# A change to a kernel

A Trainium2 kernel in raw Bass. Each change is traced through the code before it is run; then its result is given, and at the end why.

## The inputs

From the reference program:

~~~python
kernel_name = 'mk_seq_postln_d2_jaxref_r8_95e276'
~~~

The reference program's inputs, by name, type and shape:

~~~text
L0_attn_x: float32 [4, 512, 128]
L0_attn_ln_g: float32 [128]
L0_attn_ln_b: float32 [128]
L0_attn_W_h: float32 [128, 512]
L0_attn_b_h: float32 [512]
L0_attn_W_qk: float32 [128, 128]
L0_attn_b_qk: float32 [128]
L0_attn_os_gamma: float32 [4, 128]
L0_attn_os_beta: float32 [4, 128]
L0_attn_rel_emb: float32 [32, 1]
L0_attn_W_out: float32 [256, 128]
L0_attn_b_out: float32 [128]
L0_ffn_Wg: float32 [128, 8]
L0_ffn_We: float32 [8, 128, 128]
L1_attn_w_qkv: float32 [384, 128]
L1_attn_wq_map: float32 [8, 8]
L1_attn_bq_map: float32 [8]
L1_attn_wk_map: float32 [8, 8]
L1_attn_bk_map: float32 [8]
L1_attn_w_out: float32 [128, 128]
L1_ffn_bn_gamma: float32 [128]
L1_ffn_bn_beta: float32 [128]
L1_ffn_w_q: float32 [2048, 128]
L1_ffn_keys_p: float32 [8, 32, 2, 128]
L1_ffn_down: float32 [8192, 128]
L1_ffn_up: float32 [8192, 128]
~~~

## The kernel

This version passes the check below. Parts that the changes do not touch are left out, as marked.

~~~python
from contextlib import ExitStack
import numpy as np
import concourse.bass as bass
from concourse import mybir
ALU = mybir.AluOpType
ACT = mybir.ActivationFunctionType
X = mybir.AxisListType.X
F32 = mybir.dt.float32
BF16 = mybir.dt.bfloat16
F16 = mybir.dt.float16
U32 = mybir.dt.uint32
P = 128
EPS = 1e-5
MASKED = -1e30
FEAT_SCALE, SCORE_SCALE = 2.0 ** 12, 2.0 ** 14
WEIGHT_SCALE = 4096.0
class Sem:
    def __init__(self, handle, per=1, start=0):
        self.h, self.per, self.start, self.seen = handle, per, start, 0
    def at(self, b, k):
        return b * self.per + (k + self.start)
def wait(eng, s, b, k=None):
    eng.wait_ge(s.h, s.at(b, s.per if k is None else k))
def wait_last(eng, s, b):
    assert s.start
    eng.wait_ge(s.h, s.at(b, 0))
# ... lines 27 to 35 left out
def bucket_runs(group):
    row = [bucket_of(m - (group - 1)) for m in range(2 * group - 1)]
    runs, i = [], 0
    while i < len(row):
        j = i + 1
        step = row[j] - row[i] if j < len(row) and row[j] - row[i] in (0, 1) else 0
# ... lines 42 to 46 left out
def build(nc, x, ln_g, ln_b, W_h, b_h, W_qk, b_qk, os_gamma, os_beta, rel_emb, W_out, b_out, Wg, We,
          w_qkv, wq_map, bq_map, wk_map, bk_map, w_out, bn_gamma, bn_beta, w_q, keys_p, down, up, out):
    B, N, D = x.shape
    HID = W_h.shape[1] // 2
    EC = HID // P
    GROUP = 32
    T = N // P
    E = Wg.shape[1]
    HEADS, HD = D // wq_map.shape[0], wq_map.shape[0]
    QUADS = HEADS // 4
    NH, NK, _, KD = keys_p.shape
    K = 8
    SETS = 2 * NH
    EH = NK * NK // P
    PAIRS = T // 2
    ctx = ExitStack()
    with ctx:
        def sb(name, shape, dt=F32):
            return ctx.enter_context(nc.sbuf_tensor(name, shape, dt))
        def sem(name, per=1):
            s = Sem(ctx.enter_context(nc.semaphore(name)), per)
            return s
        psum = ctx.enter_context(nc.psum_tensor("psum", [P, 8, 512], F32))
        bank = [psum[:, i, :] for i in range(8)]
        ident = sb("ident", [P, P])
# ... lines 72 to 75 left out
        minus_half = sb("minus_half", [P, 1])
        same_quad = sb("same_quad", [P, 4])
        iota_e = sb("iota_e", [P, E])
        iota_k = sb("iota_k", [P, K])
        iota_lo = sb("iota_lo", [P, P, 2], F16)
        iota_hi = sb("iota_hi", [P, EH, 2], F16)
# ... lines 82 to 94 left out
        bn_g, bn_b = sb("bn_g", [P, 1]), sb("bn_b", [P, 1])
        upw, down_t = sb("upw", [P, EH, P]), sb("down_t", [P, EH, P])
        keysim = sb("keysim", [P, SETS, NK])
        x3t = sb("x3t", [P, B * N])
        x3 = sb("x3", [P, B * T, P])
        bn_raw = sb("bn_raw", [P, B, 6])
        bn_mv, bn_scale = sb("bn_mv", [P, 2]), sb("bn_scale", [P, 1])
# ... lines 102 to 118 left out
        def bc(ap, shape):
            return ap.broadcast_to(shape)
# ... lines 121 to 126 left out
        with nc.Block() as block:
# ... lines 128 to 199 left out
            def _(dve):
# ... lines 201 to 206 left out
                nc.vector.tensor_copy(iota_lo[:], bc(iota_u[:].unsqueeze(2), [P, P, 2])).then_inc(dset.h, 1)
# ... lines 208 to 211 left out
                for i in range(2):
                    nc.vector.tensor_tensor(maps_bd[:, i], same8[:],
                                            bc(bank[0][:, HD * i:HD * i + HD].unsqueeze(1), [P, HEADS, HD]),
                                            ALU.mult).then_inc(dset.h, 1)
# ... lines 216 to 231 left out
            def _(pe):
# ... lines 233 to 243 left out
                nc.tensor.transpose(bank[2][:, 3 * P:4 * P], wout1[:], ident[:]).then_inc(setup_mm.h, 1)
# ... lines 245 to 262 left out
                nc.tensor.matmul(bank[1][:, 0:GROUP], flip[:], hankel[:], start=True, stop=True).then_inc(setup_mm.h, 1)
        setup_sb.close()
        shared = Shared()
        shared.B, shared.D, shared.E, shared.EC, shared.EH, shared.GROUP = B, D, E, EC, EH, GROUP
        shared.HD, shared.HEADS, shared.HID, shared.K, shared.N, shared.NH = HD, HEADS, HID, K, N, NH
        shared.NK, shared.PAIRS, shared.QUADS, shared.SETS, shared.T, shared.arrived = NK, PAIRS, QUADS, SETS, T, arrived
        shared.b_col, shared.bank, shared.bc, shared.bet, shared.bh_gate, shared.bh_v = b_col, bank, bc, bet, bh_gate, bh_v
        shared.bias_t, shared.bn_b, shared.bn_g, shared.bn_mv, shared.bn_raw, shared.bn_scale = bias_t, bn_b, bn_g, bn_mv, bn_raw, bn_scale
        shared.bout, shared.bqk_col, shared.causal, shared.down_t, shared.dset, shared.g_col = bout, bqk_col, causal, down_t, dset, g_col
        shared.gam, shared.ident, shared.iota_e, shared.iota_hi, shared.iota_k, shared.iota_lo = gam, ident, iota_e, iota_hi, iota_k, iota_lo
        shared.keysim, shared.map_bias, shared.minus_half, shared.out, shared.same_quad, shared.upw = keysim, map_bias, minus_half, out, same_quad, upw
        shared.wcomb, shared.we, shared.wg, shared.wh, shared.wout0, shared.wout1_t = wcomb, we, wg, wh, wout0, wout1_t
# ... lines 275 to 281 stand in the diff
def layer_norm(nc, dve, spare, b, own, stats, mv, rstd, src, dst, tiles, var_ok, rstd_ok, done, ready=None):
    half = tiles // 2
    for i in range(2):
        if ready:
            ready(i)
        q = slice(half * i, half * i + half)
        for u in range(half * i, half * i + half):
            nc.vector.bn_stats(stats[:, u, :], src(u)).then_inc(own.h, 1)
            own.seen += 1
        for u in range(half * i, half * i + half):
            wait_apart(dve, spare, own, own.at(b, own.seen - half + u - half * i + 1))
            ins = nc.vector.bn_aggr(mv[:, u, :], stats[:, u, :])
        ins.then_inc(own.h, 1)
        own.seen += 1
        dve.wait_ge(own.h, own.at(b, own.seen))
        nc.vector.tensor_scalar(rstd[:, q], mv[:, q, 1:2], EPS, None, ALU.add).then_inc(var_ok.h, 1)
        var_ok.seen += 1
    for i in range(2):
        dve.wait_ge(rstd_ok.h, rstd_ok.at(b, var_ok.seen - 1 + i))
        for u in range(half * i, half * i + half):
            nc.vector.tensor_scalar(dst(u), src(u), mv[:, u, 0:1], rstd[:, u, :], ALU.subtract, ALU.mult)\
                .then_inc(done.h, 1)
def layers_loop(nc, v):
    B, N, D, T, E, EC, HID = v.B, v.N, v.D, v.T, v.E, v.EC, v.HID
    HEADS, HD, QUADS, GROUP = v.HEADS, v.HD, v.QUADS, v.GROUP
    bank, psum, ident, bc, arrived = v.bank, v.psum, v.ident, v.bc, v.arrived
    Y_BANK = (2, 6, 0, 4)
    VW = HD + 1
    ctx = ExitStack()
    with ctx:
        def sb(name, shape, dt=F32):
            return ctx.enter_context(nc.sbuf_tensor(name, shape, dt))
        primed = []
        def sem(name, per=1, start=0):
            s = Sem(ctx.enter_context(nc.semaphore(name)), per, start)
            if start:
                primed.append(s)
            return s
# ... lines 320 to 364 left out
        stats, mv, rstd = sb("stats", [P, T, 6]), sb("mv", [P, T, 2]), sb("rstd", [P, T, 1])
        pads, ident16_ok = sem("pads"), sem("ident16_ok")
        xh_ok, xht_mm, normed_ok = sem("xh_ok", T), sem("xht_mm", 1), sem("normed_ok", 1)
# ... lines 368 to 372 left out
        outt_mm, gated_ok, out_mm = sem("outt_mm", EC), sem("gated_ok", EC, 1), sem("out_mm", 1, 1)
# ... lines 374 to 392 left out
        var_ok, rstd_ok = sem("var_ok", 8), sem("rstd_ok", 8)
        spare = sem("spare").h
        own = sem("dve_own", 0)
        own.per = OWN_LAYERS
        pool_own = sem("pool_own", 2)
        with nc.Block() as block:
            @block.gpsimd
            def _(pool):
                for s in primed:
                    pool.sem_inc(s.h, 1)
# ... lines 403 to 406 left out
                def inverse_root(b, k):
                    for i in range(2):
                        q = slice(T // 2 * i, T // 2 * (i + 1))
                        wait(pool, var_ok, b, 2 * k - 1 + i)
                        nc.gpsimd.tensor_tensor(rstd[:, q], rstd[:, q], bc(v.minus_half[:].unsqueeze(1), [P, T // 2, 1]),
                                                ALU.pow).then_inc(rstd_ok.h, 1)
                with pool.Fori(0, B) as b:
                    inverse_root(b, 1)
                    wait_last(pool, x1_ok, b)
                    wait_apart(pool, spare, v.x_in, v.x_in.at(b, 16))
                    xs = v.xall[:, bass.ds(b * T, T), :]
                    nc.gpsimd.tensor_tensor(xres[:], xs, xs, ALU.add).then_inc(xres_ok.h, 1)
# ... lines 419 to 421 left out
                    wait_last(pool, out_mm, b)
                    wait_apart(pool, spare, qk_ok, qk_ok.at(b, 1))
                    for h in (1, 3):
                        nc.gpsimd.tensor_scalar(heads_t[:, h, :], qk_t[:], v.gam[:, h:h + 1], v.bet[:, h:h + 1],
                                                ALU.mult, ALU.add).then_inc(lin_ok.h, 1)
                    for k in (2, 3):
                        inverse_root(b, k)
                    for i in range(2):
                        rows = slice(2 * HEADS * 2 * i, 2 * HEADS * 2 * (i + 1))
                        wait(pool, min_ok, b, i + 1)
                        nc.gpsimd.tensor_tensor(pe_in[:, rows, 1, :], bc(pmin[:, rows].unsqueeze(2), [P, 4 * HEADS, HD]),
                                                pm[:, 2 * i:2 * i + 2].rearrange("p t h d -> p (t h) d"),
                                                ALU.subtract).then_inc(neg_ok.h, 1)
                    wait(pool, v1_ok, b)
                    nc.gpsimd.tensor_tensor(vrest[:].rearrange("p t (h d) -> p t h d", d=HD), values[:],
                                            vparts[:, :, :, 0, 0:HD], ALU.subtract).then_inc(vrest_ok.h, 1)
# ... lines 438 to 532 left out
                def step(ins, plain=False):
                    ins.then_inc(own.h, 1)
                    own.seen += 1
                    if plain:
                        wait_apart(dve, spare, own, own.at(bb, own.seen))
                    else:
                        dve.wait_ge(own.h, own.at(bb, own.seen))
# ... lines 540 to 719 left out
            def _(pe):
# ... lines 721 to 724 left out
                with pe.Fori(0, B) as b:
# ... lines 726 to 731 left out
                    wait(pe, normed_ok, b)
# ... lines 733 to 772 left out
                    ins.then_inc(out_mm.h, 1)
# ... lines 774 to 815 left out
                    def products():
                        wait(pe, v3_ok, b)
                        for u in range(T - 1):
                            for c in range(QUADS):
                                at = 4 * 3 * VW * c
# ... lines 821 to 838 left out
                    def numerators(u):
                        first = True
                        if u:
                            if u == 1:
                                wait(pe, st3_ok, b)
                            for c in range(QUADS):
                                at = 4 * 3 * VW * c
# ... lines 846 to 852 left out
                        for g in range(4):
                            for c in range(QUADS):
                                h, q = 4 * c + g, slice(P * c, P * c + P)
                                at = 3 * VW * h
# ... lines 857 to 871 left out
                    for u in range(T):
                        ins = nc.tensor.transpose(bank[2][:, P * u:P * u + P], y[:, u, :], ident[:])
                    ins.then_inc(yt_mm.h, 1)
                    wait(pe, yt_ok, b)
                    for u in range(T):
                        ins = nc.tensor.matmul(bank[3][:, P * u:P * u + P], yt[:, P * u:P * u + P], v.wout1_t[:],
                                               start=True, stop=True)
                    ins.then_inc(z3_mm.h, 1)
                    for u in range(T):
                        wait(pe, x3_ok, b, u + 1)
                        ins = nc.tensor.transpose(
# ... lines 883 to 1193 stand in the diff
        "L1_attn_w_out", "L1_ffn_bn_gamma", "L1_ffn_bn_beta", "L1_ffn_w_q", "L1_ffn_keys_p", "L1_ffn_down",
        "L1_ffn_up"]
def kernel(**inputs):
    import numpy as _np
    import concourse.bacc as _bacc
    from concourse.bass_utils import run_bass_kernel_spmd as _run
    nc = _bacc.Bacc("TRN2", target_bir_lowering=False, num_devices=1)
    arrays, args = {}, []
    for name in _INS:
        a = _np.ascontiguousarray(inputs[name])
        arrays[f"in_{name}"] = a
        args.append(nc.dram_tensor(f"in_{name}", a.shape, mybir.dt.from_np(a.dtype), kind="ExternalInput").ap())
    shape = inputs["L0_attn_x"].shape
    args.append(nc.dram_tensor("out_0", shape, F32, kind="ExternalOutput").ap())
# ... lines 1208 to 1210 left out
~~~

## The check

Each version is built for the chip and then run in the instruction-level simulator with its race detector on. The run must end, and the outputs must be finite and agree with the reference within bounds. A version can fail by a data race, a semaphore race, a deadlock, NaN or inf, wrong values, a read of memory that it has not written, or a refusal by the build. The simulator fills memory that was never written with NaN and refuses most reads of bytes that still belong to an earlier tile. The race detector takes semaphore waits and drains, with what follows from them, as order. Queue order serves between TensorE's matmuls and transposes, except in the row-tile case below; on another engine it does not order a compute instruction's write after an earlier compute instruction's read, whatever the distance. It also counts as data races, when nothing orders them, two engines on one PSUM bank and 32-partition quadrant, reads included; two matmuls from different row tiles of one tiling mode into one bank and quadrant; and two Pool instructions in which different Q7 cores both read or both write the same 16 partitions, the cores being counted from each operand's start partition. A wait on an engine's compute instruction covers its earlier compute instructions. Most reads of SBUF or PSUM bytes last written under another tensor's name are refused, padding included.

## Change 1, to the kernel above

~~~diff
--- before.py
+++ after.py
@@ -275,7 +275,7 @@
         shared.wqk, shared.x3, shared.x3t, shared.x_in, shared.xall = wqk, x3, x3t, x_in, xall
         shared.psum, shared.map_bias_all = psum, map_bias_all
         layers_loop(nc, shared)
-        peer_loop(nc, shared)
+        peer(nc, shared)
 def wait_apart(eng, spare, s, value):
     eng.wait_ge(s.h, value)
     eng.sem_inc(spare, 1)
@@ -883,311 +883,369 @@
                             bank[4][:, P * u:P * u + P], x3b[:, u, :], ident[:])
                     ins.then_inc(x3t_mm.h, 1)
 OWN_LAYERS = 77
-OWN_PEER = 30
-def peer_loop(nc, v):
-    B, N, T, NH, NK, K, SETS, EH, PAIRS = v.B, v.N, v.T, v.NH, v.NK, v.K, v.SETS, v.EH, v.PAIRS
+def peer(nc, v):
+    B, N, T, NH, NK, K, SETS, EH = v.B, v.N, v.T, v.NH, v.NK, v.K, v.SETS, v.EH
     bank, ident, bc, arrived = v.bank, v.ident, v.bc, v.arrived
     HK = NH * K
     LB = 512 // (2 * EH)
     QB = P // LB
+    TILES = B * T
+    PAIRS = TILES // 2
+    PB = T // 2
+    IN_LO = P // NK
     ctx = ExitStack()
     with ctx:
         def sb(name, shape, dt=F32):
             return ctx.enter_context(nc.sbuf_tensor(name, shape, dt))
-        primed = []
-        def sem(name, per=1, start=0):
-            s = Sem(ctx.enter_context(nc.semaphore(name)), per, start)
-            if start:
-                primed.append(s)
-            return s
-        normed, xn = sb("normed", [P, B * N]), sb("xn", [P, N])
-        keysims = sb("keysims", [P, T, SETS, NK])
-        side, side_i = sb("side", [P, T, SETS, K]), sb("side_i", [P, T, SETS, K], U32)
-        side_f = sb("side_f", [P, T, SETS, K])
+        def sem(name, per=1):
+            return Sem(ctx.enter_context(nc.semaphore(name)), per)
+        bn_inv, bn_shift = sb("bn_inv", [P, 1]), sb("bn_shift", [P, 1])
+        iota_r = sb("iota_r", [P, K, HK], F16)
+        iota_hi4 = sb("iota_hi4", [P, EH, 2], F16)
+        ident_h = sb("ident_h", [P, P], F16)
+        xn = sb("xn", [P, N])
+        keysims = sb("keysims", [P, 4, SETS, NK])
+        side, side_i = sb("side", [P, 4, SETS, K]), sb("side_i", [P, 4, SETS, K], U32)
+        side_f = sb("side_f", [P, 4, 2, K, NH], F16)
         cand = sb("cand", [P, 2, NH, K, K])
-        best, best_i = sb("best", [P, T, NH, K]), sb("best_i", [P, 2, NH, K], U32)
-        rc = sb("rc", [P, 2, 2, HK], U32)
-        eq = sb("eq", [P, 2, SETS, K, K])
-        dec = sb("dec", [P, SETS, K])
-        e_num, lohi = sb("e_num", [P, HK], U32), sb("lohi", [P, T, 2, HK], U32)
-        comp = sb("comp", [P, PAIRS, 3, 2, HK])
-        lh_t = sb("lh_t", [P, 2, P], F16)
-        w_t = sb("w_t", [P, P])
-        w_hi, w_lo = sb("w_hi", [P, P], F16), sb("w_lo", [P, P], F16)
+        best, best_i = sb("best", [P, 2, HK]), sb("best_i", [P, 2, HK], U32)
+        rc, rc16 = sb("rc", [P, 2, 2, HK], U32), sb("rc16", [P, 2, 2, HK], F16)
+        eq = sb("eq", [P, 2, K, 2, HK], F16)
+        weight = sb("weight", [P, 2, HK])
+        sides_t = sb("sides_t", [P, 2, P], F16)
+        w_t, w_hi, w_lo = sb("w_t", [P, P]), sb("w_hi", [P, P], F16), sb("w_lo", [P, P], F16)
+        in_lo, lo_t, hi_t = sb("in_lo", [P, P], F16), sb("lo_t", [P, P], F16), sb("hi_t", [P, P], F16)
         hot_lo = sb("hot_lo", [P, P // 2, P, 2], F16)
         hot_hi = sb("hot_hi", [P, P // 2, EH, 2], F16)
         hot_w = sb("hot_w", [P, 2, P // 2, 2, EH, 2], F16)
-        hid = sb("hid", [P, T, EH, P])
+        hid = sb("hid", [P, 2, T, EH, P])
         mix = sb("mix", [P, 2 * EH, P])
-        z4, o4 = sb("z4", [P, T, P]), sb("o4", [P, T, P])
-        stats, mv, rstd = sb("stats4", [P, T, 6]), sb("mv4", [P, T, 2]), sb("rstd4", [P, T, 1])
-        bn_inv = sb("bn_inv", [P, 1])
-        bn_var, bn_pow, bn_done = sem("bn_var"), sem("bn_pow"), sem("bn_done")
-        zeroed = sem("zeroed")
-        xn_ok, xn_sub, normed_ok = sem("xn_ok", 1), sem("xn_sub"), sem("normed4_ok")
-        ksim_mm, ksim_ok = sem("ksim_mm", T, 1), sem("ksim_ok", T)
-        h_mm, h_ok = sem("h_mm", EH, 1), sem("h_ok", EH)
-        side_ok, cand_ok, best_ok = sem("side_ok", T, 1), sem("cand_ok", T), sem("best_ok", T)
-        lohi_ok, sig_ok, comp_ok = sem("lohi_ok", T), sem("sig_ok", T), sem("comp_ok", T)
-        comp_mm, comp_t_ok = sem("comp_mm", PAIRS, 1), sem("comp_t_ok", PAIRS)
-        side_f_ok, eq_is, eq_ok = sem("side_f_ok", T), sem("eq_is", T), sem("eq_ok", T)
-        hot_ok, g_mm, mix_ok = sem("hot_ok", PAIRS * QB), sem("g_mm", PAIRS * QB, 1), sem("mix_ok", PAIRS * QB, 1)
-        out_mm, z4_ok, o4_ok, stored = sem("out4_mm", T, 1), sem("z4_ok", T, 1), sem("o4_ok", T), sem("stored", 16, 1)
-        var_ok, rstd_ok = sem("var4_ok", 2), sem("rstd4_ok", 2)
-        spare = sem("spare4").h
-        own = sem("dve_own4", OWN_PEER)
+        z4, o4 = sb("z4", [P, 2, 2, P]), sb("o4", [P, 2, 2, P])
+        stats, mv, rstd = sb("stats4", [P, 2, 6]), sb("mv4", [P, 2, 2, 2]), sb("rstd4", [P, 2, 2, 1])
+        bn_var, bn_pow, bn_own, bn_done = sem("bn_var"), sem("bn_pow"), sem("bn_own"), sem("bn_done")
+        tables, ident_ok, zeroed = sem("tables4"), sem("ident_h_ok"), sem("zeroed")
+        xn_ok, ksim_mm, ksim_ok = sem("xn_ok"), sem("ksim_mm"), sem("ksim_ok")
+        h_mm, h_ok = sem("h_mm", EH), sem("h_ok", EH)
+        side_ok, found_ok, side_f_ok = sem("side_ok"), sem("found_ok"), sem("side_f_ok")
+        cand_ok, best_ok, rc_ok, rc16_ok = sem("cand_ok"), sem("best_ok"), sem("rc_ok"), sem("rc16_ok")
+        eq_is, eq_ok, sig_ok = sem("eq_is"), sem("eq_ok"), sem("sig_ok")
+        dec_mm, dec_ok, split_ok = sem("dec_mm"), sem("dec_ok"), sem("split_ok")
+        hot_ok, g_mm, mix_ok = sem("hot_ok", QB), sem("g_mm", QB), sem("mix_ok", QB)
+        out_mm, z4_ok, var_ok, rstd_ok = sem("out4_mm"), sem("z4_ok"), sem("var4_ok"), sem("rstd4_ok")
+        o4_ok, stored = sem("o4_ok"), sem("stored", 16)
+        own = sem("dve_own4", 0)
         with nc.Block() as block:
             @block.sync
             def _(sp):
-                with sp.Fori(0, B) as b:
-                    wait(sp, o4_ok, b)
-                    sp.dma_start(v.out[bass.ds(b, 1), :, :].rearrange("a (t p) d -> p (a t) d", p=P), o4[:])\
-                        .then_inc(stored.h, 16)
-                sp.wait_ge(stored.h, stored.start + 16 * B)
+                for p in range(PAIRS):
+                    wait(sp, o4_ok, p)
+                    sp.dma_start(v.out[p // PB, 2 * P * (p % PB):2 * P * (p % PB + 1), :]
+                                 .rearrange("(t p) d -> p t d", p=P), o4[:, p % 2]).then_inc(stored.h, 16)
+                sp.wait_ge(stored.h, 16 * PAIRS)
             @block.gpsimd
             def _(pool):
-                for s in primed:
-                    pool.sem_inc(s.h, 1)
-                nc.gpsimd.memset(hot_w[:], 0.0).then_inc(zeroed.h, 1)
+                def candidates(u):
+                    wait(pool, side_ok, u)
+                    if u >= 2:
+                        wait(pool, best_ok, u - 2)
+                    nc.gpsimd.tensor_tensor(
+                        cand[:, u % 2], bc(side[:, u % 4, 0:NH, :].unsqueeze(3), [P, NH, K, K]),
+                        bc(side[:, u % 4, NH:SETS, :].unsqueeze(2), [P, NH, K, K]), ALU.add).then_inc(cand_ok.h, 1)
+                def numbers(u):
+                    wait(pool, side_f_ok, u)
+                    wait(pool, eq_is, u)
+                    hit = eq[:, :, :, u % 2].rearrange("p i r (h k) -> p (i r) h k", k=K)
+                    nc.gpsimd.tensor_tensor(
+                        hit, hit, bc(side_f[:, u % 4].rearrange("p i r h -> p (i r) h").unsqueeze(3), [P, 2 * K, NH, K]),
+                        ALU.mult)\
+                        .then_inc(eq_ok.h, 1)
+                def root(p):
+                    wait(pool, var_ok, p)
+                    nc.gpsimd.tensor_tensor(rstd[:, p % 2], rstd[:, p % 2],
+                                            bc(v.minus_half[:].unsqueeze(1), [P, 2, 1]), ALU.pow).then_inc(rstd_ok.h, 1)
                 pool.wait_ge(bn_var.h, 1)
                 nc.gpsimd.tensor_tensor(bn_inv[:], bn_inv[:], v.minus_half[:], ALU.pow).then_inc(bn_pow.h, 1)
-                with pool.Fori(0, B) as b:
-                    for p in range(PAIRS):
-                        for u in (2 * p, 2 * p + 1):
-                            wait(pool, side_ok, b, u + 1)
-                            if p:
-                                wait(pool, best_ok, b, u - 1)
-                            nc.gpsimd.tensor_tensor(
-                                cand[:, u % 2], bc(side[:, u, 0:NH, :].unsqueeze(3), [P, NH, K, K]),
-                                bc(side[:, u, NH:SETS, :].unsqueeze(2), [P, NH, K, K]), ALU.add)\
-                                .then_inc(cand_ok.h, 1)
-                        for u in (2 * p, 2 * p + 1):
-                            wait(pool, side_f_ok, b, u + 1)
-                            wait(pool, eq_is, b, u + 1)
-                            nc.gpsimd.tensor_tensor(
-                                eq[:, u % 2], eq[:, u % 2], bc(side_f[:, u].unsqueeze(2), [P, SETS, K, K]), ALU.mult)\
-                                .then_inc(eq_ok.h, 1)
-                    for i in range(2):
-                        q = slice(T // 2 * i, T // 2 * (i + 1))
-                        wait(pool, var_ok, b, i + 1)
-                        nc.gpsimd.tensor_tensor(rstd[:, q], rstd[:, q], bc(v.minus_half[:].unsqueeze(1), [P, T // 2, 1]),
-                                                ALU.pow).then_inc(rstd_ok.h, 1)
+                nc.gpsimd.memset(hot_w[:], 0.0).then_inc(zeroed.h, 1)
+                for u in (0, 1):
+                    candidates(u)
+                for p in range(-1, PAIRS):
+                    if p + 1 < PAIRS:
+                        for u in (2 * p + 2, 2 * p + 3):
+                            numbers(u)
+                    if p + 2 < PAIRS:
+                        for u in (2 * p + 4, 2 * p + 5):
+                            candidates(u)
+                    if p >= 0:
+                        root(p)
             @block.scalar
             def _(act):
-                act.wait_ge(normed_ok.h, B)
-                with act.Fori(0, B) as b:
-                    wait_last(act, ksim_mm, b)
-                    nc.scalar.copy(xn[:], normed[:, bass.ds(b * N, N)]).then_inc(xn_ok.h, 1)
-                    for u in range(T):
-                        wait(act, ksim_mm, b, u + 1)
-                        wait_last(act, side_ok, b)
-                        nc.scalar.copy(keysims[:, u].rearrange("p s k -> p (s k)"), bank[6 + u % 2][:])\
-                            .then_inc(ksim_ok.h, 1)
-                    wait_last(act, mix_ok, b)
-                    for c in range(EH):
-                        wait(act, h_mm, b, c + 1)
-                        nc.scalar.activation(hid[:, :, c, :], bank[6 + c % 2][:].rearrange("p (t l) -> p t l", t=T),
-                                             ACT.Gelu).then_inc(h_ok.h, 1)
-                    wait_last(act, comp_mm, b)
-                    for p in range(PAIRS):
-                        for u in (2 * p, 2 * p + 1):
-                            wait(act, side_ok, b, u + 1)
-                            nc.scalar.copy(side_f[:, u], side_i[:, u]).then_inc(side_f_ok.h, 1)
-                        for u in (2 * p, 2 * p + 1):
-                            wait(act, best_ok, b, u + 1)
-                            nc.scalar.activation(comp[:, p, 2, u % 2, :],
-                                                 best[:, u].rearrange("p h k -> p (h k)"), ACT.Sigmoid)\
-                                .then_inc(sig_ok.h, 1)
-                        for u in (2 * p, 2 * p + 1):
-                            wait(act, lohi_ok, b, u + 1)
-                            nc.scalar.copy(comp[:, p, 0:2, u % 2, :], lohi[:, u]).then_inc(comp_ok.h, 1)
-                        wait(act, comp_mm, b, p + 1)
-                        if p:
-                            wait(act, hot_ok, b, QB * p)
-                        nc.scalar.copy(w_t[:], bank[1][:, 2 * P:3 * P])
-                        nc.scalar.copy(lh_t[:].rearrange("p i l -> p (i l)"), bank[1][:, 0:2 * P])\
-                            .then_inc(comp_t_ok.h, 1)
+                def normed(b):
+                    if b:
+                        wait(act, ksim_mm, T * b - 1)
+                    nc.scalar.activation(xn[:], v.x3t[:, N * b:N * b + N], ACT.Identity, bias=bn_shift[:],
+                                         scale=v.bn_scale[:]).then_inc(xn_ok.h, 1)
+                def key_scores(u):
+                    wait(act, ksim_mm, u)
+                    if u >= 4:
+                        wait(act, found_ok, u - 4)
+                    nc.scalar.copy(keysims[:, u % 4].rearrange("p s k -> p (s k)"), bank[6][:]).then_inc(ksim_ok.h, 1)
+                def hidden(b, c):
+                    if b >= 2:
+                        wait(act, mix_ok, PB * (b - 1) - 1)
+                    wait(act, h_mm, b, c + 1)
+                    nc.scalar.activation(hid[:, b % 2, :, c, :], bank[7][:].rearrange("p (t l) -> p t l", t=T),
+                                         ACT.Gelu).then_inc(h_ok.h, 1)
+                def side_numbers(u):
+                    wait(act, found_ok, u)
+                    if u >= 4:
+                        wait(act, eq_ok, u - 4)
+                    nc.scalar.copy(side_f[:, u % 4].rearrange("p i r h -> p i h r"),
+                                   side_i[:, u % 4].rearrange("p (i h) r -> p i h r", i=2)).then_inc(side_f_ok.h, 1)
+                def rows_columns(u):
+                    wait(act, rc_ok, u)
+                    if u >= 2:
+                        wait(act, eq_is, u - 2)
+                    nc.scalar.copy(rc16[:, u % 2], rc[:, u % 2]).then_inc(rc16_ok.h, 1)
+                def sigmoids(u):
+                    wait(act, best_ok, u)
+                    if u >= 2:
+                        wait(act, dec_mm, u // 2 - 1)
+                    nc.scalar.activation(weight[:, u % 2], best[:, u % 2], ACT.Sigmoid).then_inc(sig_ok.h, 1)
+                def decoded(p):
+                    wait(act, dec_mm, p)
+                    if p:
+                        wait(act, split_ok, p - 1)
+                        wait(act, g_mm, p - 1)
+                    nc.scalar.copy(sides_t[:].rearrange("p i l -> p (i l)"), bank[1][:, 0:2 * P])
+                    nc.scalar.mul(w_hi[:], bank[1][:, 2 * P:3 * P], WEIGHT_SCALE)
+                    nc.scalar.copy(w_t[:], bank[1][:, 2 * P:3 * P]).then_inc(dec_ok.h, 1)
+                nc.scalar.copy(ident_h[:], ident[:]).then_inc(ident_ok.h, 1)
+                for c in (0, 1):
+                    hidden(0, c)
+                act.wait_ge(bn_done.h, 1)
+                normed(0)
+                for u in (0, 1):
+                    key_scores(u)
+                for u in (0, 1):
+                    side_numbers(u)
+                for p in range(-1, PAIRS):
+                    if p >= 0:
+                        decoded(p)
+                    if p >= 0 and p + 2 < PAIRS and (p + 2) % PB == 0:
+                        normed((p + 2) // PB)
+                    for u in (2 * p + 2, 2 * p + 3):
+                        if u < TILES:
+                            rows_columns(u)
+                        if u + 2 < TILES:
+                            key_scores(u + 2)
+                    if p + 1 < PAIRS:
+                        for u in (2 * p + 2, 2 * p + 3):
+                            sigmoids(u)
+                    if p < 0:
+                        for c in range(2, EH):
+                            hidden(0, c)
+                    elif p // PB + 1 < B:
+                        for c in range(EH // PB * (p % PB), EH // PB * (p % PB + 1)):
+                            hidden(p // PB + 1, c)
+                    if p + 2 < PAIRS:
+                        for u in (2 * p + 4, 2 * p + 5):
+                            side_numbers(u)
             @block.vector
             def _(dve):
-                def step(ins, plain=False):
+                def step(ins):
                     ins.then_inc(own.h, 1)
                     own.seen += 1
-                    if plain:
-                        wait_apart(dve, spare, own, own.at(bb, own.seen))
-                    else:
-                        dve.wait_ge(own.h, own.at(bb, own.seen))
+                    dve.wait_ge(own.h, own.seen)
+                def first_choice(u):
+                    wait(dve, ksim_ok, u)
+                    for s in range(SETS):
+                        ins = nc.vector.max(side[:, u % 4, s, :], keysims[:, u % 4, s, :])
+                    ins.then_inc(side_ok.h, 1)
+                    wait(dve, side_ok, u)
+                    for s in range(SETS):
+                        ins = nc.vector.max_index(side_i[:, u % 4, s, :], side[:, u % 4, s, :], keysims[:, u % 4, s, :])
+                    ins.then_inc(found_ok.h, 1)
+                def second_choice(u):
+                    wait(dve, cand_ok, u)
+                    for h in range(NH):
+                        ins = nc.vector.max(best[:, u % 2, K * h:K * h + K],
+                                            cand[:, u % 2, h].rearrange("p r c -> p (r c)"))
+                    step(ins)
+                    for h in range(NH):
+                        ins = nc.vector.max_index(best_i[:, u % 2, K * h:K * h + K], best[:, u % 2, K * h:K * h + K],
+                                                  cand[:, u % 2, h].rearrange("p r c -> p (r c)"))
+                    ins.then_inc(best_ok.h, 1)
+                    wait(dve, best_ok, u)
+                    nc.vector.tensor_scalar(rc[:, u % 2, 0, :], best_i[:, u % 2], 3, None, ALU.logical_shift_right)
+                    nc.vector.tensor_scalar(rc[:, u % 2, 1, :], best_i[:, u % 2], K - 1, None, ALU.bitwise_and)\
+                        .then_inc(rc_ok.h, 1)
+                def which_side(u):
+                    wait(dve, rc16_ok, u)
+                    nc.vector.tensor_tensor(
+                        eq[:, :, :, u % 2], bc(rc16[:, u % 2].unsqueeze(2), [P, 2, K, HK]),
+                        bc(iota_r[:].unsqueeze(1), [P, 2, K, HK]), ALU.is_equal).then_inc(eq_is.h, 1)
+                def one_hots(p):
+                    wait(dve, dec_ok, p)
+                    if p:
+                        wait(dve, g_mm, p - 1)
+                    nc.vector.tensor_scalar(in_lo[:], sides_t[:, 0], float(IN_LO), None, ALU.mult)
+                    step(nc.vector.scalar_tensor_tensor(w_lo[:], w_t[:], WEIGHT_SCALE, w_hi[:], ALU.mult, ALU.subtract))
+                    nc.vector.tensor_tensor(hi_t[:], sides_t[:, 0], in_lo[:], ALU.subtract)
+                    step(nc.vector.scalar_tensor_tensor(lo_t[:], in_lo[:], float(NK), sides_t[:, 1], ALU.mult, ALU.add))
+                    step(nc.vector.tensor_tensor(
+                        hot_hi[:], bc(hi_t[:].rearrange("p (j s) -> p j s", s=2).unsqueeze(2), [P, P // 2, EH, 2]),
+                        bc(iota_hi4[:].unsqueeze(1), [P, P // 2, EH, 2]), ALU.is_equal))
+                    for t in range(2):
+                        q = slice(HK * t, HK * t + HK)
+                        for i, w in enumerate((w_hi, w_lo)):
+                            ins = nc.vector.tensor_tensor(
+                                hot_w[q, i, :, t], hot_hi[q],
+                                bc(w[q].rearrange("p (j s) -> p j s", s=2).unsqueeze(2), [HK, P // 2, EH, 2]),
+                                ALU.mult)
+                    ins.then_inc(split_ok.h, 1)
+                    if p:
+                        normal(p - 1)
+                    for q in range(QB):
+                        lanes, pairs = slice(LB * q, LB * q + LB), slice(LB // 2 * q, LB // 2 * (q + 1))
+                        nc.vector.tensor_tensor(
+                            hot_lo[:, pairs],
+                            bc(lo_t[:, lanes].rearrange("p (j s) -> p j s", s=2).unsqueeze(2), [P, LB // 2, P, 2]),
+                            bc(v.iota_lo[:].unsqueeze(1), [P, LB // 2, P, 2]), ALU.is_equal).then_inc(hot_ok.h, 1)
+                def weigh(p):
+                    b, at = p // PB, 2 * (p % PB)
+                    for q in range(QB):
+                        wait(dve, g_mm, p, q + 1)
+                        if q == 0:
+                            wait(dve, h_ok, b)
+                        if q == 0 and p:
+                            wait(dve, out_mm, p - 1)
+                        lanes = slice(LB * q, LB * q + LB)
+                        nc.vector.scalar_tensor_tensor(
+                            mix[:, :, lanes], bank[2 + q][:].rearrange("p (l e) -> p e l", e=2 * EH), 1.0 / WEIGHT_SCALE,
+                            hid[:, b % 2, at:at + 2, :, lanes].rearrange("p t e l -> p (t e) l"),
+                            ALU.mult, ALU.mult).then_inc(mix_ok.h, 1)
+                def residual(p):
+                    wait(dve, out_mm, p)
+                    nc.vector.tensor_tensor(z4[:, p % 2], bank[0][:, 0:2 * P].rearrange("p (t d) -> p t d", t=2),
+                                            v.x3[:, 2 * p:2 * p + 2, :], ALU.add).then_inc(z4_ok.h, 1)
+                    wait(dve, z4_ok, p)
+                    for t in range(2):
+                        ins = nc.vector.bn_stats(stats[:, t, :], z4[:, p % 2, t])
+                    step(ins)
+                    for t in range(2):
+                        ins = nc.vector.bn_aggr(mv[:, p % 2, t], stats[:, t, :])
+                    step(ins)
+                    nc.vector.tensor_scalar(rstd[:, p % 2], mv[:, p % 2, :, 1:2], EPS, None, ALU.add).then_inc(var_ok.h, 1)
+                def normal(p):
+                    wait(dve, rstd_ok, p)
+                    if p >= 2:
+                        wait(dve, stored, p - 2)
+                    for t in range(2):
+                        ins = nc.vector.tensor_scalar(o4[:, p % 2, t], z4[:, p % 2, t], mv[:, p % 2, t, 0:1],
+                                                      rstd[:, p % 2, t], ALU.subtract, ALU.mult)
+                    ins.then_inc(o4_ok.h, 1)
                 arrived(dve, "bn")
-                nc.vector.bn_aggr(v.bn_mv[:], v.bn_raw[:].rearrange("p b s -> p (b s)")).then_inc(bn_done.h, 1)
-                dve.wait_ge(bn_done.h, 1)
+                nc.vector.bn_aggr(v.bn_mv[:], v.bn_raw[:].rearrange("p b s -> p (b s)")).then_inc(bn_own.h, 1)
+                dve.wait_ge(bn_own.h, 1)
                 nc.vector.tensor_scalar(bn_inv[:], v.bn_mv[:, 1:2], EPS, None, ALU.add).then_inc(bn_var.h, 1)
+                nc.vector.tensor_copy(iota_r[:], bc(v.iota_k[:].unsqueeze(2), [P, K, HK]))
+                nc.vector.tensor_scalar(iota_hi4[:], v.iota_hi[:], float(IN_LO), None, ALU.mult).then_inc(tables.h, 1)
                 dve.wait_ge(bn_pow.h, 1)
-                nc.vector.tensor_tensor(v.bn_scale[:], bn_inv[:], v.bn_g[:], ALU.mult).then_inc(bn_done.h, 1)
-                dve.wait_ge(bn_done.h, 2)
+                nc.vector.tensor_tensor(v.bn_scale[:], bn_inv[:], v.bn_g[:], ALU.mult).then_inc(bn_own.h, 1)
+                dve.wait_ge(bn_own.h, 2)
+                nc.vector.tensor_tensor(bn_shift[:], v.bn_mv[:, 0:1], v.bn_scale[:], ALU.mult).then_inc(bn_own.h, 1)
+                dve.wait_ge(bn_own.h, 3)
+                nc.vector.tensor_tensor(bn_shift[:], v.bn_b[:], bn_shift[:], ALU.subtract).then_inc(bn_done.h, 1)
+                dve.wait_ge(tables.h, 1)
                 dve.wait_ge(zeroed.h, 1)
-                for b in range(B):
-                    q = slice(N * b, N * b + N)
-                    nc.vector.tensor_scalar(normed[:, q], v.x3t[:, q], v.bn_mv[:, 0:1], v.bn_scale[:], ALU.subtract,
-                                            ALU.mult).then_inc(xn_sub.h, 1)
-                for b in range(B):
-                    q = slice(N * b, N * b + N)
-                    dve.wait_ge(xn_sub.h, b + 1)
-                    nc.vector.tensor_scalar(normed[:, q], normed[:, q], v.bn_b[:], None, ALU.add).then_inc(normed_ok.h, 1)
-                with dve.Fori(0, B) as b:
-                    bb = b
-                    own.seen = var_ok.seen = 0
-                    def first_choice(u):
-                        wait_apart(dve, spare, ksim_ok, ksim_ok.at(b, u + 1))
-                        for s in range(SETS):
-                            ins = nc.vector.max(side[:, u, s, :], keysims[:, u, s, :])
-                        step(ins, True)
-                        for s in range(SETS):
-                            ins = nc.vector.max_index(side_i[:, u, s, :], side[:, u, s, :], keysims[:, u, s, :])
-                        ins.then_inc(side_ok.h, 1)
-                    def second_choice(u):
-                        wait_apart(dve, spare, cand_ok, cand_ok.at(b, u + 1))
-                        for h in range(NH):
-                            ins = nc.vector.max(best[:, u, h, :], cand[:, u % 2, h].rearrange("p r c -> p (r c)"))
-                        step(ins, True)
-                        for h in range(NH):
-                            ins = nc.vector.max_index(best_i[:, u % 2, h, :], best[:, u, h, :],
-                                                      cand[:, u % 2, h].rearrange("p r c -> p (r c)"))
-                        ins.then_inc(best_ok.h, 1)
-                        wait(dve, best_ok, b, u + 1)
-                        flat = best_i[:, u % 2].rearrange("p h k -> p (h k)")
-                        nc.vector.tensor_scalar(rc[:, u % 2, 0, :], flat, 3, None, ALU.logical_shift_right)
-                        step(nc.vector.tensor_scalar(rc[:, u % 2, 1, :], flat, K - 1, None, ALU.bitwise_and))
-                        nc.vector.tensor_tensor(
-                            eq[:, u % 2],
-                            bc(rc[:, u % 2].rearrange("p s (h k) -> p (s h) k", k=K).unsqueeze(3), [P, SETS, K, K]),
-                            bc(v.iota_k[:].unsqueeze(1).unsqueeze(1), [P, SETS, K, K]), ALU.is_equal)\
-                            .then_inc(eq_is.h, 1)
-                    def numbers(u):
-                        wait(dve, eq_ok, b, u + 1)
-                        step(nc.vector.tensor_reduce(dec[:], eq[:, u % 2], X, ALU.add))
-                        step(nc.vector.scalar_tensor_tensor(
-                            e_num[:], dec[:, 0:NH, :].rearrange("p h k -> p (h k)"), float(NK),
-                            dec[:, NH:SETS, :].rearrange("p h k -> p (h k)"), ALU.mult, ALU.add))
-                        nc.vector.tensor_scalar(lohi[:, u, 0, :], e_num[:], P - 1, None, ALU.bitwise_and)
-                        nc.vector.tensor_scalar(lohi[:, u, 1, :], e_num[:], 7, None, ALU.logical_shift_right)\
-                            .then_inc(lohi_ok.h, 1)
-                    def one_hots(p):
-                        wait(dve, comp_t_ok, b, p + 1)
-                        if p:
-                            wait(dve, g_mm, b, QB * p)
-                        else:
-                            wait_last(dve, g_mm, b)
-                        nc.vector.tensor_scalar(w_hi[:], w_t[:], WEIGHT_SCALE, None, ALU.mult)
-                        step(nc.vector.tensor_tensor(
-                            hot_hi[:], bc(lh_t[:, 1].rearrange("p (j s) -> p j s", s=2).unsqueeze(2), [P, P // 2, EH, 2]),
-                            bc(v.iota_hi[:].unsqueeze(1), [P, P // 2, EH, 2]), ALU.is_equal))
-                        step(nc.vector.scalar_tensor_tensor(w_lo[:], w_t[:], WEIGHT_SCALE, w_hi[:], ALU.mult,
-                                                            ALU.subtract))
-                        for t in range(2):
-                            q = slice(HK * t, HK * t + HK)
-                            for i, w in enumerate((w_hi, w_lo)):
-                                ins = nc.vector.tensor_tensor(
-                                    hot_w[q, i, :, t], hot_hi[q],
-                                    bc(w[q].rearrange("p (j s) -> p j s", s=2).unsqueeze(2), [HK, P // 2, EH, 2]),
-                                    ALU.mult)
-                        for q in range(QB):
-                            lanes, pairs = slice(LB * q, LB * q + LB), slice(LB // 2 * q, LB // 2 * (q + 1))
-                            nc.vector.tensor_tensor(
-                                hot_lo[:, pairs],
-                                bc(lh_t[:, 0, lanes].rearrange("p (j s) -> p j s", s=2).unsqueeze(2), [P, LB // 2, P, 2]),
-                                bc(v.iota_lo[:].unsqueeze(1), [P, LB // 2, P, 2]), ALU.is_equal).then_inc(hot_ok.h, 1)
-                    def weigh(p, banks):
-                        for q in banks:
-                            wait(dve, g_mm, b, QB * p + q + 1)
-                            if p == 0 and q == 0:
-                                wait(dve, h_ok, b)
-                                wait_last(dve, out_mm, b)
-                            elif q == 0:
-                                wait(dve, out_mm, b, 2 * p)
-                            lanes = slice(LB * q, LB * q + LB)
-                            nc.vector.scalar_tensor_tensor(
-                                mix[:, :, lanes],
-                                bank[2 + q][:].rearrange("p (l e) -> p e l", e=2 * EH), 1.0 / WEIGHT_SCALE,
-                                hid[:, 2 * p:2 * p + 2, :, lanes].rearrange("p t e l -> p (t e) l"),
-                                ALU.mult, ALU.mult).then_inc(mix_ok.h, 1)
-                    def residual(p):
-                        wait(dve, out_mm, b, 2 * p + 2)
-                        for u in (2 * p, 2 * p + 1):
-                            nc.vector.tensor_tensor(z4[:, u, :], bank[p][:, P * (u % 2):P * (u % 2) + P],
-                                                    v.x3[:, bass.ds(b * T + u, 1), :].rearrange("p a d -> p (a d)"),
-                                                    ALU.add).then_inc(z4_ok.h, 1)
-                        wait(dve, z4_ok, b, 2 * p + 2)
-                    for u in (0, 1):
-                        first_choice(u)
-                    for u in (0, 1):
-                        second_choice(u)
-                    first_choice(2)
-                    for u in (0, 1):
-                        numbers(u)
-                    first_choice(3)
-                    one_hots(0)
-                    for u in (2, 3):
-                        second_choice(u)
-                    weigh(0, range(0, QB // 2))
-                    for u in (2, 3):
-                        numbers(u)
-                    weigh(0, range(QB // 2, QB))
-                    one_hots(1)
-                    weigh(1, range(QB))
-                    dve.wait_ge(stored.h, b * 16 + stored.start)
-                    layer_norm(nc, dve, spare, b, own, stats, mv, rstd, lambda u: z4[:, u, :], lambda u: o4[:, u, :],
-                               T, var_ok, rstd_ok, o4_ok, residual)
-                assert own.seen == own.per, own.seen
+                for u in (0, 1):
+                    first_choice(u)
+                for p in range(-1, PAIRS):
+                    if p >= 0:
+                        one_hots(p)
+                    if p + 1 < PAIRS:
+                        for u in (2 * p + 2, 2 * p + 3):
+                            second_choice(u)
+                    if p >= 0:
+                        weigh(p)
+                    if p + 1 < PAIRS:
+                        for u in (2 * p + 2, 2 * p + 3):
+                            which_side(u)
+                    if p + 2 < PAIRS:
+                        for u in (2 * p + 4, 2 * p + 5):
+                            first_choice(u)
+                    if p >= 0:
+                        residual(p)
+                normal(PAIRS - 1)
             @block.tensor
             def _(pe):
+                def key_scores(u):
+                    wait(pe, xn_ok, u // T)
+                    if u:
+                        wait(pe, ksim_ok, u - 1)
+                    nc.tensor.matmul(bank[6][:], xn[:, P * (u % T):P * (u % T) + P],
+                                     v.keysim[:].rearrange("p s k -> p (s k)"), start=True, stop=True)\
+                        .then_inc(ksim_mm.h, 1)
+                def hidden(b, c):
+                    if EH * b + c:
+                        pe.wait_ge(h_ok.h, EH * b + c)
+                    nc.tensor.matmul(bank[7][:], v.down_t[:, c, :], v.x3t[:, N * b:N * b + N],
+                                     start=True, stop=True).then_inc(h_mm.h, 1)
+                def decoded(p):
+                    wait(pe, eq_ok, 2 * p + 1)
+                    wait(pe, sig_ok, 2 * p + 1)
+                    if p:
+                        wait(pe, dec_ok, p - 1)
+                    for i in range(2):
+                        for r in range(K):
+                            nc.tensor.matmul(bank[1][:, P * i:P * i + P],
+                                             eq[:, i, r].rearrange("p t k -> p (t k)"), ident_h[:],
+                                             start=(r == 0), stop=(r == K - 1))
+                    nc.tensor.transpose(bank[1][:, 2 * P:3 * P], weight[:].rearrange("p t k -> p (t k)"), ident[:])\
+                        .then_inc(dec_mm.h, 1)
+                def gathered(p):
+                    for q in range(QB):
+                        wait(pe, hot_ok, p, q + 1)
+                        if p:
+                            wait(pe, mix_ok, p - 1, q + 1)
+                        for lane in range(LB * q, LB * q + LB):
+                            for i in range(2):
+                                c = 2 * EH * (lane % LB)
+                                ins = nc.tensor.matmul(
+                                    bank[2 + q][:, c:c + 2 * EH], hot_lo[:, lane // 2, :, lane % 2],
+                                    hot_w[:, i, lane // 2, :, :, lane % 2].rearrange("p t e -> p (t e)"),
+                                    start=(i == 0), stop=(i == 1))
+                        ins.then_inc(g_mm.h, 1)
+                def outputs(p):
+                    wait(pe, mix_ok, p)
+                    if p:
+                        wait(pe, z4_ok, p - 1)
+                    for t in range(2):
+                        for e in range(EH):
+                            ins = nc.tensor.matmul(bank[0][:, P * t:P * t + P], mix[:, EH * t + e, :],
+                                                   v.upw[:, e, :], start=(e == 0), stop=(e == EH - 1))
+                    ins.then_inc(out_mm.h, 1)
                 arrived(pe, "peer")
-                with pe.Fori(0, B) as b:
-                    wait(pe, xn_ok, b)
-                    for u in range(T):
-                        if u >= 2:
-                            wait(pe, ksim_ok, b, u - 1)
-                        nc.tensor.matmul(bank[6 + u % 2][:], xn[:, P * u:P * u + P],
-                                         v.keysim[:].rearrange("p s k -> p (s k)"), start=True, stop=True)\
-                            .then_inc(ksim_mm.h, 1)
-                    for c in range(EH):
-                        if c < 2:
-                            wait(pe, ksim_ok, b, T - 1 + c)
-                        else:
-                            wait(pe, h_ok, b, c - 1)
-                        nc.tensor.matmul(bank[6 + c % 2][:], v.down_t[:, c, :], v.x3t[:, bass.ds(b * N, N)],
-                                         start=True, stop=True).then_inc(h_mm.h, 1)
-                    def transposes(p):
-                        wait(pe, comp_ok, b, 2 * p + 2)
-                        for i in range(3):
-                            ins = nc.tensor.transpose(bank[1][:, P * i:P * i + P],
-                                                      comp[:, p, i].rearrange("p t k -> p (t k)"), ident[:])
-                        ins.then_inc(comp_mm.h, 1)
-                    def gathered(p):
-                        for q in range(QB):
-                            wait(pe, hot_ok, b, QB * p + q + 1)
-                            if p:
-                                wait(pe, mix_ok, b, q + 1)
-                            for lane in range(LB * q, LB * q + LB):
-                                for i in range(2):
-                                    c = 2 * EH * (lane % LB)
-                                    ins = nc.tensor.matmul(
-                                        bank[2 + q][:, c:c + 2 * EH], hot_lo[:, lane // 2, :, lane % 2],
-                                        hot_w[:, i, lane // 2, :, :, lane % 2].rearrange("p t e -> p (t e)"),
-                                        start=(i == 0), stop=(i == 1))
-                            ins.then_inc(g_mm.h, 1)
-                    def outputs(p):
-                        wait(pe, mix_ok, b, QB * p + QB)
-                        for t in range(2):
-                            for e in range(EH):
-                                ins = nc.tensor.matmul(bank[p][:, P * t:P * t + P], mix[:, EH * t + e, :],
-                                                       v.upw[:, e, :], start=(e == 0), stop=(e == EH - 1))
-                            ins.then_inc(out_mm.h, 1)
-                    wait_last(pe, z4_ok, b)
-                    transposes(0)
-                    gathered(0)
-                    transposes(1)
-                    outputs(0)
-                    gathered(1)
-                    outputs(1)
+                pe.wait_ge(ident_ok.h, 1)
+                for c in (0, 1):
+                    hidden(0, c)
+                for u in (0, 1):
+                    key_scores(u)
+                for p in range(-1, PAIRS):
+                    if p >= 0:
+                        decoded(p)
+                        gathered(p)
+                    if p + 2 < PAIRS:
+                        for u in (2 * p + 4, 2 * p + 5):
+                            key_scores(u)
+                    if p < 0:
+                        for c in range(2, EH):
+                            hidden(0, c)
+                    elif p // PB + 1 < B:
+                        for c in range(EH // PB * (p % PB), EH // PB * (p % PB + 1)):
+                            hidden(p // PB + 1, c)
+                    if p >= 0:
+                        outputs(p)
 _INS = ["L0_attn_x", "L0_attn_ln_g", "L0_attn_ln_b", "L0_attn_W_h", "L0_attn_b_h", "L0_attn_W_qk", "L0_attn_b_qk",
         "L0_attn_os_gamma", "L0_attn_os_beta", "L0_attn_rel_emb", "L0_attn_W_out", "L0_attn_b_out", "L0_ffn_Wg",
         "L0_ffn_We", "L1_attn_w_qkv", "L1_attn_wq_map", "L1_attn_bq_map", "L1_attn_wk_map", "L1_attn_bk_map",
~~~

### Trace

1. The hunks, in order.
   - Call site: `peer_loop(nc, shared)` becomes `peer(nc, shared)`.
   - Buffers: `normed`, `comp`, `dec`, `e_num`, `lohi` and `lh_t` go. `iota_r`, `iota_hi4`, `ident_h`, `rc16`, `weight`, `sides_t`, `in_lo`, `lo_t`, `hi_t` and `bn_shift` arrive, and `hid` doubles.
   - Semaphores: those with a primed start lose it; thresholds are numbers, most of them counted by tile `u` or pair `p`.
   - SP: one store per pair, two `o4` slots, `stored`.
   - Pool: `candidates`, `numbers`, `root`.
   - ACT: batch norm by `activation`, key scores on bank 6, Gelu on bank 7, sigmoids, `decoded` from bank 1.
   - DVE: choices, `which_side`, `one_hots`, `weigh`, `residual`, `normal`.
   - PE: `decoded` sums and transposes into bank 1, `gathered` uses banks 2 to 5, `outputs` uses bank 0.

2. Shapes. `HK = NH * K` and two tiles fill 128 columns of `weight`, so HK = 64, NH = 8, SETS = 16. Bank 6 takes SETS * NK = 512 columns, so NK = 32 and EH = 8. Then LB = 32, QB = 4, and `IN_LO = P // NK` = 4. A hid bank of 512 columns viewed as T tiles of 128 gives T = 4 and PB = 2. The main space change is `hid`, 16384 to 32768 bytes, partly paid by `normed`, `eq` and `comp`. The peer tensors come to roughly 105 KiB, far from the limit with the layer tensors released, so space is no issue.

3. Does the unrolled pipeline deadlock? Start: ACT `hidden(0, 0)` waits `h_mm` 1, which PE gives after `ident_ok` 1. PE `key_scores(0)` waits `xn_ok` 1, which ACT gives after `bn_done`. DVE waits `bn_pow` and `zeroed`, both on Pool before its first `candidates`. At p = -1 DVE takes `second_choice(0)`, ACT copies `rc16`, DVE `which_side(0)`, Pool `numbers(0)`, and PE `decoded(0)` waits `eq_ok` 2 and `sig_ok` 2. A middle trip p = 2: `one_hots(2)` waits `dec_ok` 3, from ACT `decoded(2)`; `normal(1)` waits `rstd_ok` 2, from `root(1)`, fed by `residual(1)` of the previous trip. The last trip skips the look-ahead through `p + 1 < PAIRS` and ends on `normal(PAIRS - 1)`. Every producer precedes its consumer; no cycle.

4. Are the slots of `eq` reused safely? `which_side(u)` writes `eq[:, :, :, u % 2]` after `rc16_ok` u+1. ACT issues `rows_columns(2p + 2)` after `decoded(p)`, which waited `dec_mm` p+1, and the increment is on the transpose after all matmuls reading `eq`. ACT copies from bank 1 do not collide with PE: the next `decoded` waits `dec_ok`. This closes.

5. DVE one-engine dependencies in `one_hots`: `in_lo` is written, then `step(... w_lo ...)` waits for an instruction after it, which covers it. `hi_t` is covered by the step on `lo_t`, and `hot_hi` has its own step before `hot_w`. ACT's rewriting of `w_hi`, `w_t` and `sides_t` waits `split_ok` and `g_mm`. The last reader of `lo_t` is covered by `g_mm` before the next pair. No data race appears there.

6. Do two stores share a semaphore harmfully? `normal(p)` waits `stored` at 16 * (p - 1), while SP may have issued DMA p - 1 after `wait(sp, o4_ok, p)`. For p = 2, DMA 0 and DMA 1 can both be in flight and the wait is for 16. The Trainium skill's DMA page warns that such a threshold can be filled in part by the later transfer. This is a possible semaphore race. Both stores go out on one SP queue with equal shapes, and PE and DVE work of a whole pair separates them; whether the detector counts it depends on how it treats increments of one queue, which nothing printed settles. It is kept as a possible fault.

7. Is the decoding arithmetic right? The removed code formed `e_num` = row * 32 + column, then `lohi` with `P - 1` masked for lo and shifted by 7 for hi. So hi = row >> 2 and lo = (row & 3) * 32 + column. In the new code PE sums eight fp16 hits against `ident_h`, giving exact row and column numbers in `sides_t[:, 0]` and `sides_t[:, 1]`. The layout agrees: `side_f` is stored as (i, r, h), and `hit` multiplies with the same order.

8. Next comes `nc.vector.tensor_scalar(in_lo[:], sides_t[:, 0], float(IN_LO), None, ALU.mult)`. Then `hi_t` = row - in_lo, and `lo_t` = in_lo * 32 + column. `iota_hi4` is `v.iota_hi` times 4, that is 0, 4, ..., 28. For `hi_t` to match 4 * (row >> 2), `in_lo` has to be row mod 4. With the multiply, row = 5 and column = 7 give in_lo = 20, hi_t = -15 and lo_t = 647. The expected values are 1, 4 and 39.

9. Could later lines make that consistent? `hot_hi` compares `hi_t` = -3 * row with 0, 4, ..., 28: it matches only at row = 0. `hot_lo` compares lo_t with `v.iota_lo`, whose P entries must number 0 to 127 to match the old masked lo; 647 matches none. So every choice whose row is not 0 contributes nothing, 31 of the 32 rows being lost. `gathered` then yields zeros for these experts, `weigh` multiplies them with `hid`, and `residual` adds almost nothing but `x3`. All numbers are finite: 128 * 31 + 31 = 3999 fits fp16, and the zeros are ordinary.

10. Remaining places. `bn_shift` = b - mean * scale, in-place after its wait, agrees with the former subtract, multiply and add. `weigh` reads `hid[:, b % 2, at:at + 2]` after `h_ok` 8b + 8, and ACT rewrites that slot after `mix_ok` of batch b - 2's last pair. `hot_w` is zeroed before DVE writes it, through `zeroed`. These close.

11. Weighing: the multiply in `in_lo` is wrong for nearly every chosen expert on every schedule, and no printed line undoes it. The `stored` threshold is only a possible semaphore race and would be reported earlier if the detector counts it. The forecast is that the run ends with finite outputs that lack most of the expert sum and miss the reference.

Verdict before the run: it gives wrong values (chance of passing: 4 in 100).

### Result

The version failed with a semaphore race.

~~~text
SemaphoreRace: DVE (I-2852) waits for semaphore $228 stored >= 16, which can be met by SP (I-1730) (incremented it to 16) and also by SP (I-1732) (incremented it to 32): on hardware the wait may pass after either.
~~~

## Trying a fix

Step 6 found it: DVE in `normal(2)` waits for `stored` >= 16, meant for SP's first store, I-1730, while I-1732, which brings 32, may already be in flight. SP must order consecutive stores. Step 8's separate `in_lo` fault is mended too, with a remainder.

~~~diff
--- before.py
+++ after.py
@@ -940,4 +940,6 @@
                 for p in range(PAIRS):
                     wait(sp, o4_ok, p)
+                    if p:
+                        wait(sp, stored, p - 1)
                     sp.dma_start(v.out[p // PB, 2 * P * (p % PB):2 * P * (p % PB + 1), :]
                                  .rearrange("(t p) d -> p t d", p=P), o4[:, p % 2]).then_inc(stored.h, 16)
@@ -1089,5 +1091,5 @@
                     if p:
                         wait(dve, g_mm, p - 1)
-                    nc.vector.tensor_scalar(in_lo[:], sides_t[:, 0], float(IN_LO), None, ALU.mult)
+                    nc.vector.tensor_scalar(in_lo[:], sides_t[:, 0], float(IN_LO), None, ALU.mod)
                     step(nc.vector.scalar_tensor_tensor(w_lo[:], w_t[:], WEIGHT_SCALE, w_hi[:], ALU.mult, ALU.subtract))
                     nc.vector.tensor_tensor(hi_t[:], sides_t[:, 0], in_lo[:], ALU.subtract)
~~~

SP now issues store p only after `stored` reaches 16 * p, so every later increment follows the counted ones; both `o4` slots remain, and no cycle arises because store p - 1 needs nothing from store p. With the remainder, row 5 and column 7 give 1, 4 and 39. The main risks are that the build refuses `ALU.mod` on DVE, or that a further fault was hidden by the early stop. Chance of passing: 85 in 100.

The patched version was refused by the build.

~~~text
DOES NOT COMPILE: (TensorScalarPtr: I-2384)Source Kernel "kernel:"File "kernel.py",line 1093 [INTERNAL_ERROR] [NCC_IXCG864] ISA check failed
 6# 0x00005638C382E59B in bin/walrus_driver
[cut]
~~~

### A second try, on top of the first

The first try's `ALU.mod` was a form that the build does not take, so its store ordering is still untested. The message, cut after the stack, names line 1093; counted from the printed hunk with the two added lines, that is the `in_lo` instruction, a `tensor_scalar` on DVE. The operation was new to the printed code, and with `ALU.mult` the version had passed the build. The remainder is still needed: row 5 and column 7 must give 1, 4 and 39. Since `IN_LO` is 4, row mod 4 is the row's two low bits. The code already applies `ALU.bitwise_and` to U32 tiles for `rc`. The repair therefore casts the row to U32, masks it with `IN_LO - 1` and casts it back to `in_lo`, with a wait between dependent DVE instructions.

~~~diff
--- before.py
+++ after.py
@@ -916,4 +916,5 @@
         w_t, w_hi, w_lo = sb("w_t", [P, P]), sb("w_hi", [P, P], F16), sb("w_lo", [P, P], F16)
         in_lo, lo_t, hi_t = sb("in_lo", [P, P], F16), sb("lo_t", [P, P], F16), sb("hi_t", [P, P], F16)
+        row_u = sb("row_u", [P, P], U32)
         hot_lo = sb("hot_lo", [P, P // 2, P, 2], F16)
         hot_hi = sb("hot_hi", [P, P // 2, EH, 2], F16)
@@ -1091,5 +1092,7 @@
                     if p:
                         wait(dve, g_mm, p - 1)
-                    nc.vector.tensor_scalar(in_lo[:], sides_t[:, 0], float(IN_LO), None, ALU.mod)
+                    step(nc.vector.tensor_copy(row_u[:], sides_t[:, 0]))
+                    step(nc.vector.tensor_scalar(row_u[:], row_u[:], IN_LO - 1, None, ALU.bitwise_and))
+                    nc.vector.tensor_copy(in_lo[:], row_u[:])
                     step(nc.vector.scalar_tensor_tensor(w_lo[:], w_t[:], WEIGHT_SCALE, w_hi[:], ALU.mult, ALU.subtract))
                     nc.vector.tensor_tensor(hi_t[:], sides_t[:, 0], in_lo[:], ALU.subtract)
~~~

Rows are whole numbers from 0 to 31, so both casts are exact and the mask gives 0 to 3. The step on `w_lo` still covers the last copy, and it also orders the next pair's write of `row_u`. The new tile takes 512 bytes per partition. `own.seen` grows freely in the unrolled code. The ordered stores now get their first run; a further hidden fault is the remaining risk. Chance of passing: 87 in 100.

The patched version passed the check.

The run confirms that the patched version, not run on a chip, passes with both mends together; neither was tested alone, and no run showed the values of the multiply by itself. The patch cures the race, but it orders more than the slots of `o4` need. SP holds each store until the previous one has landed, so two stores no longer overlap, though DVE can still fill one slot while the other is stored. The first try's "SP must order consecutive stores" is too strict: a separate semaphore for each slot would meet the rule as well, since store p follows the wait in `normal(p)` for store p - 2.

## Why change 1 failed

The deciding rule: when two transfers count on one semaphore, an increment that a wait does not count, and that no earlier wait shows to have landed, is safe only when it is ordered after the wait or after the increments that the wait counted. The Trainium skill's DMA page gives the reason: the DMA engines that share a transfer post their increments separately, so a later transfer can fill an earlier threshold.

The output on a chip can be harmed. `normal(2)` could overwrite `o4[:, 0]` while pair 0's store still reads it, and the output would be wrong (not run).

The earlier `peer_loop` was protected because `dve.wait_ge(stored.h, b * 16 + stored.start)` preceded the writes that released the next store.

The rule for the second fault is that `hi_t` and `in_lo` must split the row into a multiple of `IN_LO` and a remainder below it. That is what the masked row supplies.

The trace in hindsight. Step 6 found the right lines and then weakened them: "PE and DVE work of a whole pair separates them; whether the detector counts it depends on how it treats increments of one queue, which nothing printed settles". Time between issues was taken for order. The check, which takes semaphore waits and drains as order, and the DMA page's rule of one semaphore per in-flight slot both settle it, since no wait on pair 0's store precedes pair 1's. The step also misnumbers a wait: DMA p - 1 follows `wait(sp, o4_ok, p - 1)`.

Step 11 therefore ranked the values first and wrongly forecast a run that ends, although the race holds for the printed waits on any schedule and stops the run before outputs are compared.

The arithmetic of steps 7 to 9 holds: `in_lo` as 4 * row is a second fault, which the first run did not show because it stopped before outputs were compared, and the patched version mends it with the mask. That `v.iota_hi` holds 0 to 7 and `v.iota_lo` 0 to 127 is inferred from the earlier decoding, since the line that sets `iota_hi` and the one that fills `iota_u`, from which `iota_lo` is copied, are left out. Step 2's total is low: the peer tensors add up to about 116 KiB, not 105, which still leaves room.

To carry over. When two transfers count on one semaphore, as when a single store buffer becomes two slots, check whether the second's increments are ordered after the wait for the first or after the first's increments. If they are ordered after neither, and no earlier wait shows them to have landed, a threshold meant for the first is unsafe, even on one queue.
